# A change to a kernel

A Trainium2 kernel in Tile for eight cores. Each change is traced through the code before it is run; then its result is given, and at the end why.

## The inputs

From the reference program:

~~~python
kernel_name = 'mk_prb_d2_jaxref_r8_03e24e'
~~~

The reference program's inputs, by name, type and shape, before any split over the cores:

~~~text
L0_attn_x: bfloat16 [8, 256, 128]
L0_attn_Wq: bfloat16 [128, 128]
L0_attn_bq: bfloat16 [128]
L0_attn_Wk: bfloat16 [128, 128]
L0_attn_bk: bfloat16 [128]
L0_attn_Wv: bfloat16 [128, 128]
L0_attn_bv: bfloat16 [128]
L0_attn_Wo: bfloat16 [128, 128]
L0_attn_bo: bfloat16 [128]
L0_ffn_gate_w: bfloat16 [8, 128]
L0_ffn_experts_gate_up: bfloat16 [8, 352, 128]
L0_ffn_experts_down: bfloat16 [8, 128, 176]
L0_ffn_shared_gate_w: bfloat16 [352, 128]
L0_ffn_shared_up_w: bfloat16 [352, 128]
L0_ffn_shared_down_w: bfloat16 [128, 352]
L0_ffn_shared_expert_gate_w: bfloat16 [1, 128]
L1_attn_Wq: bfloat16 [128, 1024]
L1_attn_bq: bfloat16 [1024]
L1_attn_Wkv: bfloat16 [128, 256]
L1_attn_bkv: bfloat16 [256]
L1_attn_Wo: bfloat16 [1024, 128]
L1_ffn_wg_red: bfloat16 [16, 128]
L1_ffn_wg: bfloat16 [8, 16]
L1_ffn_w1: bfloat16 [8, 128, 512]
L1_ffn_b1: bfloat16 [8, 512]
L1_ffn_w2: bfloat16 [8, 512, 128]
L1_ffn_b2: bfloat16 [8, 128]
~~~

## The kernel

This version passes the check below.

~~~python
import math
from contextlib import ExitStack
import numpy as np
import concourse.bass as bass
from concourse import mybir
import ml_dtypes
AF = mybir.ActivationFunctionType
ALU = mybir.AluOpType
BF = mybir.dt.bfloat16
HF = mybir.dt.float16
F32 = mybir.dt.float32
I32 = mybir.dt.int32
AX = mybir.AxisListType
EN = mybir.EngineType
NEG = -1.0e30
CAP = 64
NDYN = 3
NS = (8 + NDYN) * CAP
def input_shard_spec():
    return {"L0_attn_x": (("core_a", "core_b", "hbm"), None, None)}
class _Table:
    def __init__(self):
        self.parts, self.at, self.n = [], {}, 0
    def add(self, name, a, kind="f16"):
        a = np.asarray(a, np.float32)
        full = np.zeros((128, a.shape[1]), np.float32)
        full[: a.shape[0]] = a
        if kind == "f16":
            bits = full.astype(np.float16).view(np.uint16)
        elif kind == "bf16":
            bits = full.astype(ml_dtypes.bfloat16).view(np.uint16)
        else:
            bits = full.view(np.uint16)
        self.at[name] = (self.n, bits.shape[1], kind)
        self.parts.append(bits)
        self.n += bits.shape[1]
        if self.n % 2:
            self.parts.append(np.zeros((128, 1), np.uint16))
            self.n += 1
    def array(self):
        return np.ascontiguousarray(np.concatenate(self.parts, 1)).view(np.float16)
    def views(self, tile):
        dts = {"f16": HF, "bf16": BF, "f32": F32}
        out = {}
        for k, (o, n, kind) in self.at.items():
            ap = tile[:, o:o + n]
            out[k] = ap if kind == "f16" else ap.bitcast(dts[kind])
        return out
def _tables():
    p = np.arange(128)
    ta = _Table()
    eye = np.eye(128, dtype=np.float32)
    ta.add("ident", eye)
    ta.add("nident", -eye)
    h = np.arange(16)
    i, j = h % 4, h // 4
    ta.add("hm", (p[:, None] // 8 == h), "f32")
    ta.add("aug", (p[:, None] == 32 * j + 8 * ((i + 1) % 4)), "f32")
    tb = _Table()
    q, k = p[:, None], p[None, :]
    tb.add("mask_qk", np.where(k <= q, 0.0, NEG), "bf16")
    tb.add("mask_kq", np.where(q <= k, 0.0, NEG), "bf16")
    tb.add("ones", np.ones((128, 128)))
    tb.add("triu", (q < k))
    pos = np.arange(256, dtype=np.float32)[:, None]
    inv = np.exp(-math.log(10000.0) * np.arange(0, 128, 2, dtype=np.float32) / 128).astype(np.float32)
    ang = pos * inv[None, :]
    pe = np.zeros((256, 128), np.float32)
    pe[:, 0::2] = np.sin(ang)
    pe[:, 1::2] = np.cos(ang)
    tb.add("peT", np.ascontiguousarray(pe.T))
    e = np.arange(8)
    tb.add("lte", (e[:, None] < e[None, :]))
    tb.add("lti", (e[:, None] <= e[None, :]))
    tb.add("lt64", 64.0 * (e[:, None] < e[None, :]))
    tb.add("eidx", e[:, None])
    tb.add("iota64", np.broadcast_to(64.0 * np.arange(1, 4), (128, 3)))
    tb.add("offs", np.concatenate([0.0 * e, 64.0 * e, 512.0 - 64.0 - 64.0 * e])[None, :])
    tb.add("rev", np.broadcast_to(8.0 - e, (128, 8)))
    tb.add("iotab", np.broadcast_to(np.array([0, 1, 2, 99]), (128, 4)))
    tb.add("slot", p[:, None] + 128.0 * np.arange(6)[None, :], "f32")
    tb.add("iota", np.broadcast_to(np.arange(NS), (128, NS)))
    return ta, tb
def kernel(tc, ins, outs):
    nc = tc.nc
    out = outs[0]
    V, S_, G, T = nc.vector, nc.scalar, nc.gpsimd, nc.tensor
    ta, tb = _tables()
    ta_d = nc.inline_tensor(ta.array(), name="ta")
    tb_d = nc.inline_tensor(tb.array(), name="tb")
    with (
        nc.allow_non_contiguous_dma(reason="small weights"),
        nc.allow_low_precision(reason="16-bit operands"),
        tc.sbuf_pool(name="w", bufs=1) as wp,
        tc.sbuf_pool(name="work", bufs=2) as kp,
        tc.psum_pool(name="ps_s", bufs=2) as ps_s,
        tc.psum_pool(name="ps_st", bufs=2) as ps_st,
        tc.psum_pool(name="ps_o", bufs=1) as ps_o,
        tc.psum_pool(name="ps_m", bufs=3) as ps_m,
        ExitStack() as stack,
    ):
        stack.enter_context(tc.manual_schedule(engines={EN.PE, EN.Activation, EN.DVE, EN.SP, EN.Pool}))
        cnt = [0]
        def sb(shape, dt=BF, name=None, pool=wp, **kw):
            cnt[0] += 1
            return pool.tile(list(shape), dt, name=name or f"t{cnt[0]}", **kw)
        def pm(shape, dt=F32, pool=ps_m, tag="m"):
            cnt[0] += 1
            return pool.tile(list(shape), dt, name=f"pm{cnt[0]}", tag=tag)
        def mm(o, l, r, start=False):
            T.matmul(o, l, r, start=start, stop=True, skip_group_check=True)
        def col(ap):
            return ap.rearrange("(o c) -> o c", o=1)
        x_in = sb([128, 2, 128], name="x_in")
        tat = sb([128, ta.n], HF, name="tat")
        w0 = sb([128, 4, 128], name="w0")
        rg = sb([9, 128], name="rg")
        rb = sb([2, 128], name="rb")
        rc_ = sb([11, 128], name="rc_")
        bo = sb([1, 128], name="bo")
        guT = sb([128, 2816], name="guT")
        sgu = sb([128, 2, 3, 128], name="sgu")
        sdn = sb([128, 352], name="sdn")
        nc.sync.dma_start(out=x_in[:], in_=ins["L0_attn_x"][0].rearrange("(p t) c -> p t c", t=2))
        nc.scalar.dma_start(out=tat[:], in_=ta_d[:])
        nc.sync.dma_start(out=w0[:, 1, :], in_=ins["L0_attn_Wk"][:, :])
        nc.scalar.dma_start(out=w0[:, 0, :], in_=ins["L0_attn_Wq"][:, :])
        nc.gpsimd.dma_start(out=rb[0:1, :], in_=col(ins["L0_attn_bq"]))
        nc.gpsimd.dma_start(out=rb[1:2, :], in_=col(ins["L0_attn_bk"]))
        nc.gpsimd.dma_start(out=rg[8:9, :], in_=ins["L0_ffn_shared_expert_gate_w"][:, :])
        nc.sync.dma_start(out=rg[0:8, :], in_=ins["L0_ffn_gate_w"][:, :])
        S_.preload_act_table_set("silu_and_others")
        nc.sync.dma_start_transpose(out=guT[:], in_=ins["L0_ffn_experts_gate_up"].rearrange("e i h -> (e i) h"))
        nc.sync.dma_start(out=w0[:, 2, :], in_=ins["L0_attn_Wv"][:, :])
        for w, nm in enumerate(("shared_gate_w", "shared_up_w")):
            src = ins["L0_ffn_" + nm][:, :]
            nc.sync.dma_start(out=sgu[:, w], in_=bass.AP(tensor=src.tensor, offset=src.offset,
                                                         ap=[[128, 128], [112 * 128, 3], [1, 128]]))
        nc.sync.dma_start(out=sdn[:], in_=ins["L0_ffn_shared_down_w"][:, :])
        nc.sync.dma_start(out=w0[:, 3, :], in_=ins["L0_attn_Wo"][:, :])
        nc.sync.dma_start(out=rc_[0:2, :], in_=ins["L1_attn_bkv"].rearrange("(h d) -> h d", d=128))
        nc.sync.dma_start(out=rc_[2:3, :], in_=col(ins["L0_attn_bv"]))
        nc.sync.dma_start(out=rc_[3:11, :], in_=ins["L1_attn_bq"].rearrange("(h d) -> h d", d=128))
        dnr = ins["L0_ffn_experts_down"].rearrange("e h i -> (e h) i")
        dA = sb([128, 8, 128], name="dA")
        dB = sb([128, 7, 128], name="dB")
        dC = sb([128, 8, 128], name="dC")
        nc.sync.dma_start_transpose(out=dA[:].rearrange("p e h -> p (e h)"), in_=dnr[:, 0:128])
        A = ta.views(tat)
        ident, nident = A["ident"], A["nident"]
        eps = sb([128, 1], F32, name="eps")
        V.memset(eps[:], 1e-5)
        junk = sb([128, 256], HF, name="junk")
        V.memset(junk[:].bitcast(F32), 0.0)
        mhalf = sb([128, 2], F32, name="mhalf")
        V.memset(mhalf[:], -0.5)
        onesb = sb([1, 128], HF, name="onesb")
        V.memset(onesb[:], 1.0)
        mx = sb([128, 4, 2, 128], HF, name="mx")
        V.memset(mx[:].bitcast(F32), 0.0)
        v0 = sb([128, 2, 16, 9], HF, name="v0")
        V.memset(v0[:, :, :, 8:9], 1.0)
        obank = ps_o.tile([128, 512], F32, name="obank", tag="o")
        fill = [True]
        def warm(n, bank=None):
            for _ in range(n):
                if bank is None:
                    mm(obank[:, 384:512], junk[:, 0:128], junk[:, 128:256], start=fill[0])
                    fill[0] = False
                else:
                    mm(bank[:], junk[:, 0:128], junk[:, 128:256], start=True)
        warm(32)
        def stats(src, tag):
            st = sb([128, 2, 6], F32, name=f"st{tag}")
            mv = sb([128, 2, 2], F32, name=f"mv{tag}")
            for t in range(2):
                V.bn_stats(st[:, t, :], src[:, t, :])
            for t in range(2):
                V.bn_aggr(mv[:, t, :], st[:, t, :])
            return mv
        def normalise(src, mv, rs, tag, dst):
            xn = sb([128, 2, 128], HF, name=f"xn{tag}")
            for t in range(2):
                V.tensor_scalar(xn[:, t, :], src[:, t, :], mv[:, t, 0:1], rs[:, t:t + 1], ALU.subtract, ALU.mult)
            pt = pm([128, 2, 128], HF)
            for t in range(2):
                T.transpose(pt[:, t, :], xn[:, t, :], ident)
            V.tensor_copy(dst, pt[:])
            return xn
        mv0 = stats(x_in, "0")
        rs0 = sb([128, 2], F32, name="rs0")
        ve0 = sb([128, 2], F32, name="ve0")
        V.tensor_scalar(ve0[:], mv0[:, :, 1], 1e-5, None, ALU.add)
        G.tensor_tensor(rs0[:], ve0[:], mhalf[:], ALU.pow)
        identb = sb([128, 128], name="identb")
        V.tensor_copy(identb[:], ident)
        xnT = sb([128, 256], HF, name="xnT")
        xn = normalise(x_in, mv0, rs0, "0", xnT[:].rearrange("c (t p) -> c t p", t=2))
        pgw = pm([128, 9])
        mm(pgw[:], rg[:], ident[0:9, 0:9], start=True)
        gwT = sb([128, 9], name="gwT")
        S_.copy(gwT[:], pgw[:])
        pb0 = pm([128, 2])
        mm(pb0[:], rb[:], ident[0:2, 0:2], start=True)
        b0 = sb([128, 2], F32, name="b0")
        S_.copy(b0[:], pb0[:])
        warm(4)
        hh = sb([128, 4, 12, CAP], HF, name="hh")
        pq = pm([128, 256])
        mm(pq[:], w0[:, 0, :], xnT[:], start=True)
        pk = pm([128, 256])
        mm(pk[:], w0[:, 1, :], xnT[:], start=True)
        qT0 = sb([128, 256], HF, name="qT0")
        kT0 = sb([128, 256], HF, name="kT0")
        kx = sb([128, 16, 256], HF, name="kx")
        V.tensor_scalar(qT0[:], pq[:], b0[:, 0:1], None, ALU.add)
        S_.activation(kT0[:], pk[:], AF.Identity, bias=b0[:, 1:2])
        pl = pm([128, 2, 9])
        for t in range(2):
            mm(pl[:, t, :], xnT[:, t * 128:(t + 1) * 128], gwT[:], start=(t == 0))
        warm(18)
        lg = sb([128, 2, 9], F32, name="lg")
        S_.copy(lg[:], pl[:])
        def mask_k(eng, i, j):
            h = 4 * j + i
            eng.tensor_scalar(kx[:, h, :], kT0[:], A["hm"][:, h:h + 1], A["aug"][:, h:h + 1], ALU.mult, ALU.add)
        heads = [(i, j) for i in range(4) for j in range(4)]
        for n in range(2):
            mask_k(V, *heads[n])
        for n in range(2, 16):
            mask_k(G, *heads[n])
        sc0 = 1.0 / math.sqrt(8.0)
        po = obank[:, 0:288].rearrange("p (t h d) -> p t h d", t=2, h=16)
        on = sb([128, 2, 16, 8], HF, name="on")
        qm = sb([128, 4, 256], HF, name="qm")
        def l0_s(i, j):
            pss = ps_s.tile([128, 2, 256], F32, name=f"s{i}{j}", tag="s")
            for qt in range(2):
                mm(pss[:, qt, :], qT0[:, qt * 128:(qt + 1) * 128], kx[:, 4 * j + i, :], start=(qt == 0))
            return pss
        def l0_m(i, j, pss):
            V.reduce_max(mx[:, i, :, 32 * j + 8 * ((i + 1) % 4)], pss[:], axis=AX.X)
        def l0_neg(i):
            pn = pm([128, 256])
            mm(pn[:], ident, qT0[:], start=True)
            for qt in range(2):
                mm(pn[:, qt * 128:(qt + 1) * 128], mx[:, i, qt, :], nident)
            S_.copy(qm[:, i, :], pn[:])
        pTs = {}
        def l0_exp(i, j):
            pst = ps_st.tile([128, 2, 256], F32, name=f"st{i}{j}", tag="st")
            for kt in range(2):
                mm(pst[:, kt, :], kx[:, 4 * j + i, kt * 128:(kt + 1) * 128], qm[:, i, :], start=(kt == 0))
            pT = sb([128, 2, 256], name=f"pT{i}{j}", pool=kp, tag="pT", bufs=3)
            S_.activation(pT[:], pst[:], AF.Exp, scale=sc0)
            pTs[i, j] = pT
        def l0_pv(i, j):
            h = 4 * j + i
            pT = pTs.pop((i, j))
            for qt in range(2):
                for kt in range(2):
                    mm(po[:, qt, h, :], pT[:, kt, qt * 128:(qt + 1) * 128], v0[:, kt, h, :],
                       start=((i, j) == heads[0] and qt == 0 and kt == 0))
        def l0_norm(i):
            rec = sb([128, 2, 4], F32, name=f"rec{i}")
            V.reciprocal(rec[:], po[:, :, i::4, 8])
            V.tensor_tensor(on[:, :, i::4, :], po[:, :, i::4, 0:8], rec[:].unsqueeze(3).to_broadcast([128, 2, 4, 8]), ALU.mult)
        suT = sb([128, 2, 3, 128], name="suT")
        dS = sb([128, 3, 128], name="dS")
        def shared_T(dst, src):
            p = pm([128, 3, 128], BF)
            for j in range(3):
                T.transpose(p[:, j, :], src(j), identb[:])
            S_.copy(dst, p[:])
        hT = sb([128, 15, 256], HF, name="hT")
        sg = sb([128, 15, 256], HF, name="sg")
        xw = sb([128, 9, 256], HF, name="xw")
        def up(o, which, c, src):
            if c < 8:
                e = c
                mm(o[:, :], guT[:, e * 352 + 176 * which:e * 352 + 176 * which + 128], src(e), start=True)
            elif c < 12:
                for s in range(2):
                    e = 2 * (c - 8) + s
                    f = e * 352 + 176 * which + 112
                    mm(o[64 * s:64 * s + 64, :], guT[:, f:f + 64], src(e), start=True)
            else:
                mm(o[:, :], suT[:, which, c - 12, :], src(8), start=True)
        PAIRS = [(0, 2), (2, 2), (4, 2), (6, 2), (8, 2), (10, 2), (12, 2), (14, 1)]
        def ffn_g(p):
            c, n = PAIRS[p]
            pg = pm([128, n, 256], pool=ps_st, tag="st")
            for s in range(n):
                up(pg[:, s, :], 0, c + s, lambda e: xnT[:])
            S_.activation(sg[:, c:c + n, :], pg[:], AF.Silu)
        def ffn_u(p):
            c, n = PAIRS[p]
            pu = pm([128, n, 256])
            for s in range(n):
                up(pu[:, s, :], 1, c + s, lambda e: xw[:, e, :])
            V.tensor_tensor(hT[:, c:c + n, :], sg[:, c:c + n, :], pu[:], ALU.mult)
        def down(pa, p):
            c0, n = PAIRS[p]
            for c in range(c0, c0 + n):
                for t in range(2):
                    ts = slice(t * 128, (t + 1) * 128)
                    if c < 8:
                        l, r = hT[0:112, c, ts], dA[0:112, c, :]
                    elif c < 12:
                        l, r = hT[:, c, ts], dB[:, 2 * (c - 8), :]
                    else:
                        k = 112 if c < 14 else 128
                        l, r = hT[0:k, c, ts], dS[0:k, c - 12, :]
                    mm(pa[:, t, :], l, r)
        top = sb([128, 2, 8], F32, name="top")
        for t in range(2):
            V.max(top[:, t, :], lg[:, t, 0:8])
        ex = sb([128, 2, 9], F32, name="ex")
        V.tensor_copy(ex[:, :, 8:9], lg[:, :, 8:9])
        V.tensor_tensor(ex[:, :, 0:8], lg[:, :, 0:8], top[:, :, 0:1].to_broadcast([128, 2, 8]), ALU.subtract)
        th = sb([128, 2, 9], F32, name="th")
        S_.activation(th[:], ex[:], AF.Tanh, scale=0.5)
        msk = sb([128, 2, 8], F32, name="msk")
        V.tensor_tensor(msk[:], lg[:, :, 0:8], top[:, :, 1:2].to_broadcast([128, 2, 8]), ALU.is_ge)
        s00 = l0_s(0, 0)
        l0_m(0, 0, s00)
        num = sb([128, 2, 9], F32, name="num")
        V.tensor_scalar(num[:], th[:], 1.0, None, ALU.add)
        den = sb([128, 2, 8], F32, name="den")
        V.tensor_scalar(den[:], th[:, :, 0:8], -1.0, 1.0, ALU.mult, ALU.add)
        V.reciprocal(den[:], den[:])
        s01 = l0_s(0, 1)
        ffn_g(0)
        ffn_g(1)
        l0_m(0, 1, s01)
        ee = sb([128, 2, 8], F32, name="ee")
        V.tensor_tensor(ee[:], num[:, :, 0:8], den[:], ALU.mult)
        wt = sb([128, 2, 9], HF, name="wt")
        V.tensor_scalar(wt[:, :, 8:9], num[:, :, 8:9], 0.5, None, ALU.mult)
        ssum = sb([128, 2], F32, name="ssum")
        V.reduce_sum(ssum[:], ee[:], axis=AX.X)
        V.tensor_tensor(ee[:], ee[:], msk[:], ALU.mult)
        V.reciprocal(ssum[:], ssum[:])
        s02 = l0_s(0, 2)
        ffn_g(2)
        V.tensor_tensor(wt[:, :, 0:8], ee[:], ssum[:].unsqueeze(2).to_broadcast([128, 2, 8]), ALU.mult)
        l0_m(0, 2, s02)
        s03 = l0_s(0, 3)
        ffn_g(3)
        shared_T(suT[:, 0], lambda j: sgu[:, 0, j, :])
        pwt = pm([9, 2, 128], HF)
        for t in range(2):
            T.transpose(pwt[:, t, :], wt[:, t, :], ident)
        wT = sb([9, 256], HF, name="wT")
        S_.copy(wT[:], pwt[:].rearrange("e t n -> e (t n)"))
        wd = tc.dram_tile([9, 256], HF, name="wd")
        wb = sb([128, 9, 256], HF, name="wb")
        nc.sync.dma_start(out=wd[:, :], in_=wT[:])
        nc.sync.dma_start(out=wb[:], in_=wd[:, :].partition_broadcast(128))
        nc.sync.dma_start_transpose(out=dB[:].rearrange("p e h -> p (e h)"), in_=bass.AP(
            tensor=dnr.tensor, offset=dnr.offset + 112, ap=[[176, 896], [1, 128]]))
        nc.sync.dma_start_transpose(out=dC[:].rearrange("p e h -> p (e h)"), in_=dnr[:, 48:176])
        for e in range(9):
            G.tensor_tensor(xw[:, e, :], xnT[:], wb[:, e, :], ALU.mult)
        l0_m(0, 3, s03)
        s10 = l0_s(1, 0)
        ffn_g(4)
        l0_m(1, 0, s10)
        pv = pm([128, 2, 128])
        for t in range(2):
            mm(pv[:, t, :], xnT[:, t * 128:(t + 1) * 128], w0[:, 2, :], start=(t == 0))
        S_.copy(v0[:, :, :, 0:8], pv[:].rearrange("p t (h d) -> p t h d", d=8))
        s11 = l0_s(1, 1)
        l0_neg(0)
        l0_m(1, 1, s11)
        ffn_g(5)
        s12 = l0_s(1, 2)
        ffn_g(6)
        l0_m(1, 2, s12)
        ffn_g(7)
        s13 = l0_s(1, 3)
        l0_m(1, 3, s13)
        S_.preload_act_table_set("natural_log_exp_and_others")
        shared_T(suT[:, 1], lambda j: sgu[:, 1, j, :])
        nc.sync.dma_start(out=bo[:], in_=col(ins["L0_attn_bo"]))
        wgr = sb([16, 128], name="wgr")
        nc.sync.dma_start(out=wgr[:], in_=ins["L1_ffn_wg_red"][:, :])
        wg = sb([8, 16], name="wg")
        nc.sync.dma_start(out=wg[:], in_=ins["L1_ffn_wg"][:, :])
        tbt = sb([128, tb.n], HF, name="tbt")
        nc.sync.dma_start(out=tbt[:], in_=tb_d[:])
        B = tb.views(tbt)
        wkv1 = sb([128, 256], name="wkv1")
        nc.sync.dma_start(out=wkv1[:], in_=ins["L1_attn_Wkv"][:, :])
        wq1 = sb([128, 1024], name="wq1")
        nc.sync.dma_start(out=wq1[:], in_=ins["L1_attn_Wq"][:, :])
        wo1 = sb([128, 8, 128], name="wo1")
        nc.sync.dma_start(out=wo1[:], in_=ins["L1_attn_Wo"].rearrange("(h d) e -> d h e", d=128))
        b1s = sb([8, 512], name="b1s")
        nc.sync.dma_start(out=b1s[:], in_=ins["L1_ffn_b1"][:, :])
        b2f = sb([8, 128], name="b2f")
        nc.sync.dma_start(out=b2f[:], in_=ins["L1_ffn_b2"][:, :])
        w1 = sb([128, 8, 512], name="w1")
        nc.sync.dma_start(out=w1[:], in_=ins["L1_ffn_w1"].rearrange("e c f -> c e f"))
        w2 = sb([128, 8, 4, 128], name="w2")
        nc.sync.dma_start(out=w2[:], in_=ins["L1_ffn_w2"].rearrange("e (p k) c -> p e k c", k=4))
        prc = pm([128, 11])
        mm(prc[:], rc_[:], ident[0:11, 0:11], start=True)
        bc = sb([128, 11], F32, name="bc")
        S_.copy(bc[:], prc[:])
        bk1 = sb([128, 1], F32, name="bk1")
        S_.mul(bk1[:], bc[:, 0:1], 1.0 / math.sqrt(128.0))
        bkv1, bv0, bq1 = bc[:, 0:2], bc[:, 2:3], bc[:, 3:11]
        G.tensor_copy(dB[64:128, 0:7:2, :], dC[64:128, 1:8:2, :])
        P1 = sb([128, 8, 512], HF, name="P1")
        peq = sb([128, 8, 256], HF, name="peq")
        for h in range(8):
            G.tensor_scalar(peq[:, h, :], B["peT"], bq1[:, h:h + 1], None, ALU.add)
        G.memset(P1[:, :, 0:128], 0.0)
        vw = sb([128, 2, 8, 128], HF, name="vw")
        E64 = sb([8, 12, CAP], HF, name="E64")
        G.tensor_copy(E64[:, 0:8, :], ident[0:8, 0:8].unsqueeze(2).to_broadcast([8, 8, CAP]))
        pa = None
        l0_m(*heads[8], l0_s(*heads[8]))
        for n, (i, j) in enumerate(heads):
            if n < 7:
                l0_m(*heads[9 + n], l0_s(*heads[9 + n]))
            l0_exp(i, j)
            if n < 8:
                if n == 2:
                    shared_T(dS[:], lambda j: sdn[:, 112 * j:112 * j + 128])
            if n in (1, 5, 9):
                l0_neg(1 + n // 4)
            if n == 7:
                pa = pm([128, 2, 128], pool=ps_s, tag="s")
                mm(pa[:, 0, :], onesb[:], bo[:], start=True)
                mm(pa[:, 1, :], onesb[:], bo[:])
            if 7 <= n < 15:
                ffn_u(n - 7)
            if n >= 9:
                down(pa, n - 9)
            if n > 1:
                l0_pv(*heads[n - 2])
            if n in (6, 10, 14):
                l0_norm(n // 4 - 1)
            if n == 6:
                wgf = sb([8, 16], F32, name="wgf")
                ss = sb([8, 1], F32, name="ss")
                V.tensor_tensor(wgf[:], wg[:], wg[:], ALU.mult)
                V.reduce_sum(ss[:], wgf[:], axis=AX.X)
                V.tensor_scalar(ss[:], ss[:], 1e-8, None, ALU.max)
            if n == 8:
                S_.activation(ss[:], ss[:], AF.Ln)
                S_.activation(ss[:], ss[:], AF.Exp, scale=-0.5)
                wgu = sb([8, 16], HF, name="wgu")
                V.tensor_scalar(wgu[:], wg[:], ss[:], None, ALU.mult)
            if n == 10:
                pgu = pm([16, 8])
                mm(pgu[:], wgu[:], ident[0:8, 0:8], start=True)
                wguT = sb([16, 8], HF, name="wguT")
                V.tensor_copy(wguT[:], pgu[:])
            if n == 12:
                pgm = pm([128, 8])
                mm(pgm[:], wgr[:], wguT[:], start=True)
                gm = sb([128, 8], HF, name="gm")
                V.tensor_copy(gm[:], pgm[:])
        l0_pv(*heads[14])
        down(pa, 7)
        l0_pv(*heads[15])
        l0_norm(3)
        fb = pm([128, 128])
        warm(8, fb)
        pot = pm([128, 2, 128], HF)
        oT = sb([128, 2, 128], HF, name="oT")
        for t in range(2):
            T.transpose(pot[:, t, :], on[:, t].rearrange("p h d -> p (h d)"), ident)
        S_.activation(oT[:, 0, :], pot[:, 0, :], AF.Identity, bias=bv0)
        V.tensor_scalar(oT[:, 1, :], pot[:, 1, :], bv0, None, ALU.add)
        warm(3, fb)
        x1 = sb([128, 2, 128], F32, name="x1")
        st1 = sb([128, 2, 6], F32, name="st1")
        mv1 = sb([128, 2, 2], F32, name="mv1")
        for t in range(2):
            mm(pa[:, t, :], oT[:, t, :], w0[:, 3, :])
        for t in range(2):
            V.tensor_tensor(x1[:, t, :], pa[:, t, :], x_in[:, t, :], ALU.add)
        for t in range(2):
            V.bn_stats(st1[:, t, :], x1[:, t, :])
        for t in range(2):
            V.bn_aggr(mv1[:, t, :], st1[:, t, :])
        warm(24, fb)
        rs1 = sb([128, 2], F32, name="rs1")
        ve1 = sb([128, 2], F32, name="ve1")
        S_.activation(ve1[:], mv1[:, :, 1], AF.Ln, bias=eps[:])
        S_.activation(rs1[:], ve1[:], AF.Exp, scale=-0.5)
        ynT = sb([128, 256], HF, name="ynT")
        yn = sb([128, 2, 128], HF, name="yn")
        for t in range(2):
            V.tensor_scalar(yn[:, t, :], x1[:, t, :], mv1[:, t, 0:1], rs1[:, t:t + 1], ALU.subtract, ALU.mult)
        pyn = pm([128, 2, 128], HF)
        for t in range(2):
            T.transpose(pyn[:, t, :], yn[:, t, :], ident)
        warm(4, fb)
        S_.copy(ynT[:, 0::2], pyn[:, 0, :])
        V.tensor_copy(ynT[:, 1::2], pyn[:, 1, :])
        qT = sb([128, 8, 256], HF, name="qT")
        k1 = sb([128, 256], HF, name="k1")
        v1 = sb([128, 256], HF, name="v1")
        sc1 = 1.0 / math.sqrt(128.0)
        def q_pair(h, on_act):
            pq1 = pm([128, 2, 256])
            for s in range(2):
                mm(pq1[:, s, :], wq1[:, (h + s) * 128:(h + s + 1) * 128], ynT[:], start=(s == 0))
            if on_act:
                mm(pq1[:], ident, peq[:, h:h + 2, :])
                S_.copy(qT[:, h:h + 2, :], pq1[:])
            else:
                V.tensor_tensor(qT[:, h:h + 2, :], peq[:, h:h + 2, :], pq1[:], ALU.add)
        GR = [(1, 0, 2), (1, 2, 2), (0, 0, 4), (1, 4, 2), (1, 6, 2), (0, 4, 4)]
        nm = sb([128, 16], F32, name="nm")
        rsum = sb([128, 16], F32, name="rsum")
        rcp = sb([128, 16], F32, name="rcp")
        dg = sb([128, 16, 128], HF, name="dg")
        Pq = sb([128, 6, 512], HF, name="Pq")
        ss_ = {}
        def gcol(g):
            return sum(n for _, _, n in GR[:g])
        def scores(g):
            qt, h0, n = GR[g]
            w = 512 // n
            pool, tag = ((ps_s, "s"), (ps_st, "st"))[g % 2]
            pss = pm([128, n, w], pool=pool, tag=tag)
            for s in range(n):
                mm(pss[:, s, :], qT[:, h0 + s, qt * 128:qt * 128 + 128], k1[:, 0:w], start=(s == 0))
            mm(pss[:, :, w - 128:w], ident, B["mask_qk"].unsqueeze(1).to_broadcast([128, n, 128]))
            ss_[g] = pss
        def rowmax(g):
            c, n = gcol(g), GR[g][2]
            V.reduce_max(nm[:, c:c + n], ss_[g][:], axis=AX.X, negate=True)
        def expo(g):
            c, n = gcol(g), GR[g][2]
            w = 512 // n
            for s in range(n):
                S_.activation(Pq[:, g, s * w:(s + 1) * w], ss_[g][:, s, :], AF.Exp, bias=nm[:, c + s:c + s + 1],
                              accum_out=rsum[:, c + s:c + s + 1])
        def recip(g):
            c, n = gcol(g), GR[g][2]
            V.reciprocal(rcp[:, c:c + n], rsum[:, c:c + n])
            for s in range(n):
                G.tensor_scalar(dg[:, c + s, :], ident, rcp[:, c + s:c + s + 1], None, ALU.mult)
        pts = {}
        def turn(g):
            qt, h0, n = GR[g]
            c, w = gcol(g), 512 // n
            pt = pm([128, n, w])
            for s in range(n):
                for kt in range(w // 128):
                    o = w - 128 * (kt + 1)
                    lo = s * w + kt * 128
                    mm(pt[:, s, o:o + 128], Pq[:, g, lo:lo + 128], dg[:, c + s, :], start=(s == 0 and kt == 0))
            pts[g] = pt
        def turned(g, on_act):
            qt, h0, n = GR[g]
            src = pts[g][:]
            if qt == 0:
                dst = P1[:, h0:h0 + 4, 256:384]
            else:
                base = P1[:, h0:h0 + 2, 128:256]
                dst = bass.AP(tensor=base.tensor, offset=base.offset, ap=[base.ap[0], [512, 2], [256, 2], [1, 128]])
                src = src.rearrange("p s (b q) -> p s b q", b=2)
            (S_.copy if on_act else V.tensor_copy)(dst, src)
        def l1_vw(kt, hf, on_act):
            pvw = pm([128, 512])
            mm(pvw[:], v1[:, kt * 128:(kt + 1) * 128], wo1[:, hf * 4:hf * 4 + 4, :].rearrange("d h e -> d (h e)"),
               start=True)
            (S_.copy if on_act else V.tensor_copy)(vw[:, kt, hf * 4:hf * 4 + 4, :], pvw[:].rearrange("p (h e) -> p h e", e=128))
        acc = obank[:, 0:256].rearrange("p (t c) -> p t c", t=2)
        first = [True]
        def l1_pv(h):
            for t in range(2):
                mm(acc[:, t, :], P1[:, h, 256 + t:512:2], vw[:, 0, h, :], start=first[0])
                first[0] = False
                mm(acc[:, t, :], P1[:, h, t:256:2], vw[:, 1, h, :])
        pk1 = pm([128, 256])
        mm(pk1[:], wkv1[:, 0:128], ynT[:], start=True)
        mm(pk1[:], ident, B["peT"])
        S_.activation(k1[:], pk1[:], AF.Identity, bias=bk1[:], scale=sc1)
        q_pair(0, True)
        q_pair(2, False)
        pl1 = pm([128, 2, 8], pool=ps_s, tag="s")
        for t in range(2):
            mm(pl1[:, t, :], ynT[:, t::2], gm[:], start=(t == 0))
        m1 = sb([128, 2], F32, name="m1")
        V.reduce_max(m1[:], pl1[:], axis=AX.X)
        l1 = sb([128, 2, 8], F32, name="l1")
        scores(0)
        q_pair(4, True)
        V.tensor_tensor(l1[:], pl1[:], m1[:].unsqueeze(2).to_broadcast([128, 2, 8]), ALU.subtract)
        rowmax(0)
        scores(1)
        pv1 = pm([128, 256])
        mm(pv1[:], wkv1[:, 128:256], ynT[:], start=True)
        S_.activation(v1[:], pv1[:], AF.Identity, bias=bkv1[:, 1:2])
        rev = B["rev"].unsqueeze(1).to_broadcast([128, 2, 8])
        ohr = sb([128, 2, 8], HF, name="ohr")
        V.scalar_tensor_tensor(ohr[:], l1[:], 0.0, rev, ALU.is_ge, ALU.mult)
        rowmax(1)
        om = sb([128, 2], HF, name="om")
        V.reduce_max(om[:], ohr[:], axis=AX.X)
        q_pair(6, False)
        expo(0)
        scores(2)
        oh = sb([128, 2, 8], HF, name="oh")
        V.tensor_tensor(oh[:], om[:].unsqueeze(2).to_broadcast([128, 2, 8]), rev, ALU.is_equal)
        rowmax(2)
        l1_vw(0, 0, True)
        expo(1)
        pcn = pm([8, 1])
        for t in range(2):
            mm(pcn[:], oh[:, t, :], B["ones"][:, 0:1], start=(t == 0))
        scores(3)
        recip(0)
        rowmax(3)
        cmp = sb([8, 3], HF, name="cmp")
        V.tensor_tensor(cmp[:], B["iota64"][0:8, :], pcn[:].to_broadcast([8, 3]), ALU.is_lt)
        recip(1)
        nb = sb([8, 1], HF, name="nb")
        V.reduce_sum(nb[:], cmp[:], axis=AX.X)
        expo(2)
        turn(0)
        scores(4)
        turned(0, False)
        rowmax(4)
        e1 = sb([128, 2, 8], F32, name="e1")
        S_.activation(e1[:], l1[:], AF.Exp)
        expo(3)
        prk = pm([128, 2, 3, 8])
        for t in range(2):
            mm(prk[:, t], onesb[:], B["offs"][0:1, :], start=(t == 0))
            mm(prk[:, t, 0, :], B["triu"], oh[:, t, :])
        mm(prk[:, 1, 0, :], B["ones"], oh[:, 0, :])
        for t in range(2):
            mm(prk[:, t, 2, :], nb[:].to_broadcast([8, 128]), B["lt64"][0:8, :])
        recip(2)
        px = sb([128, 2, 3, 8], F32, name="px")
        V.tensor_tensor(px[:], prk[:], oh[:].unsqueeze(2).to_broadcast([128, 2, 3, 8]), ALU.mult)
        turn(1)
        scores(5)
        turned(1, False)
        pr = sb([128, 2, 3], F32, name="pr")
        V.reduce_sum(pr[:], px[:], axis=AX.X)
        l1_vw(1, 0, True)
        expo(4)
        recip(3)
        ps = sb([128, 2], F32, name="ps")
        V.scalar_tensor_tensor(ps[:], pr[:, :, 0], 64.0, pr[:, :, 2], ALU.is_ge, ALU.mult)
        V.tensor_tensor(pr[:, :, 1], pr[:, :, 0], pr[:, :, 1], ALU.add)
        V.tensor_tensor(ps[:], ps[:], pr[:, :, 1], ALU.add)
        rowmax(5)
        pbs = pm([8, 2])
        mm(pbs[:, 0:1], B["lte"][0:8, :], nb[:], start=True)
        mm(pbs[:, 1:2], B["lti"][0:8, :], nb[:])
        turn(2)
        turned(2, True)
        expo(5)
        bs = sb([8, 2], F32, name="bs")
        V.tensor_copy(bs[:], pbs[:])
        D = sb([128, 2, NS], HF, name="D")
        psh = sb([128, 2], HF, name="psh")
        V.tensor_copy(psh[:], ps[:])
        Eg = sb([8, 4], HF, name="Eg")
        V.tensor_scalar(Eg[:], B["iotab"][0:8, :], bs[:, 0:1], None, ALU.is_ge)
        recip(4)
        E = sb([8, 4], HF, name="E")
        V.scalar_tensor_tensor(E[:], B["iotab"][0:8, :], bs[:, 1:2], Eg[:], ALU.is_lt, ALU.mult)
        for t in range(2):
            V.tensor_scalar(D[:, t, :], B["iota"], ps[:, t:t + 1], None, ALU.is_equal)
        ppb = pm([128, 2, 128])
        for t in range(2):
            mm(ppb[:, t, :], psh[:, t:t + 1].to_broadcast([128, 128]), ident, start=(t == 0))
        pbc = sb([128, 256], HF, name="pbc")
        S_.copy(pbc[:], ppb[:].rearrange("p t n -> p (t n)"))
        pei = pm([1, 4])
        mm(pei[:], B["eidx"][0:8, :], E[:], start=True)
        ei = sb([1, 4], I32, name="ei")
        V.tensor_copy(ei[:], pei[:])
        turn(3)
        turned(3, False)
        V.tensor_copy(E64[:, 8:12, :], E[:].unsqueeze(2).to_broadcast([8, 4, CAP]))
        l1_vw(0, 1, True)
        S_.preload_act_table_set("gelu_and_others")
        xg = sb([128, NS], HF, name="xg")
        def gather(lo, hi):
            pxg = pm([128, hi - lo])
            for t in range(2):
                mm(pxg[:], yn[:, t, :], D[:, t, lo:hi], start=(t == 0))
            V.tensor_copy(xg[:, lo:hi], pxg[:])
        for h in range(4):
            l1_pv(h)
        gather(0, 512)
        recip(5)
        turn(4)
        turned(4, False)
        l1_vw(1, 1, False)
        gather(512, NS)
        w1d = sb([128, NDYN, 512], name="w1d")
        w2d = sb([128, NDYN, 4, 128], name="w2d")
        for b in range(NDYN):
            e = nc.sync.value_load(ei[0:1, b:b + 1], min_val=0, max_val=7)
            nc.sync.dma_start(out=w1d[:, b, :], in_=ins["L1_ffn_w1"][bass.ds(e, 1)].rearrange("o c f -> c (o f)"))
            nc.sync.dma_start(out=w2d[:, b], in_=ins["L1_ffn_w2"][bass.ds(e, 1)].rearrange("o (p k) c -> p (o k) c", k=4))
        def w1k(b, k):
            return w1[:, b, k::4] if b < 8 else w1d[:, b - 8, k::4]
        def w2k(b, k):
            return w2[:, b, k, :] if b < 8 else w2d[:, b - 8, k, :]
        E64f = E64[:].rearrange("e b s -> e (b s)")
        y = sb([128, 6, 128], HF, name="y")
        DT = sb([128, 6, 256], HF, name="DT")
        def ffn1_up(b0_, n, m, k, pool, tag):
            ph = pm([128, n * CAP], pool=pool, tag=tag)
            mm(ph[:], b1s[:, k::4], E64f[:, b0_ * CAP:(b0_ + n) * CAP], start=True)
            for b in range(b0_, b0_ + m):
                mm(ph[:, (b - b0_) * CAP:(b - b0_ + 1) * CAP], w1k(b, k), xg[:, b * CAP:(b + 1) * CAP])
            S_.activation(hh[:, k, b0_:b0_ + n, :].rearrange("p b s -> p (b s)"), ph[:], AF.Gelu)
        def ffn1_bias(py, b0_, n):
            for j in range(n // 2):
                lo = (b0_ + 2 * j) * CAP
                mm(py[:, j, :], E64f[:, lo:lo + 128], b2f[:], start=(j == 0))
        def ffn1_down(py, b0_, m, k):
            for b in range(b0_, b0_ + m):
                h = 64 * (b % 2)
                mm(py[h:h + 64, (b - b0_) // 2, :], hh[:, k, b, :], w2k(b, k))
        def slots(j):
            return G.tensor_scalar(DT[:, j, :], pbc[:], B["slot"][:, j:j + 1], None, ALU.is_equal)
        s1 = sb([128, 2], F32, name="s1")
        sc = sb([128, 2], F32, name="sc")
        V.reduce_sum(s1[:], e1[:], axis=AX.X)
        for j in range(6):
            hold = slots(j)
        V.reciprocal(sc[:], s1[:])
        ffn1_up(0, 8, 8, 0, ps_s, "s")
        ffn1_up(0, 8, 8, 1, ps_s, "s")
        turn(5)
        turned(5, False)
        for h in range(4, 6):
            l1_pv(h)
        ffn1_up(0, 8, 8, 2, ps_st, "st")
        pyA = pm([128, 4, 128])
        ffn1_bias(pyA, 0, 8)
        ffn1_down(pyA, 0, 8, 0)
        ffn1_up(0, 8, 8, 3, ps_st, "st")
        for h in range(6, 8):
            l1_pv(h)
        xs = sb([128, 2, 128], F32, name="xs")
        V.tensor_tensor(xs[:], acc[:], x1[:], ALU.add)
        ffn1_up(8, 4, NDYN, 0, ps_s, "s")
        ffn1_down(pyA, 0, 8, 1)
        ffn1_up(8, 4, NDYN, 1, ps_s, "s")
        ffn1_down(pyA, 0, 8, 2)
        ffn1_up(8, 4, NDYN, 2, ps_st, "st")
        ffn1_up(8, 4, NDYN, 3, ps_st, "st")
        ffn1_down(pyA, 0, 8, 3)
        V.tensor_copy(y[:, 0:4, :], pyA[:])
        pyB = pm([128, 2, 128])
        ffn1_bias(pyB, 8, 4)
        for k in range(4):
            ffn1_down(pyB, 8, NDYN, k)
        S_.copy(y[:, 4:6, :], pyB[:])
        pcb = pm([128, 2, 128])
        mine = sb([128, 2, 128], name="mine")
        for t in range(2):
            for j in range(4):
                mm(pcb[:, t, :], DT[:, j, t * 128:(t + 1) * 128], y[:, j, :], start=(t == 0 and j == 0))
        for t in range(2):
            for j in range(4, 6):
                mm(pcb[:, t, :], DT[:, j, t * 128:(t + 1) * 128], y[:, j, :])
        for t in range(2):
            V.scalar_tensor_tensor(mine[:, t, :], pcb[:, t, :], sc[:, t:t + 1], xs[:, t, :], ALU.mult, ALU.add)
        stack.close()
        tc.hold_ready_signals([list(range(8))], behind=hold.ins)
        every = sb([128, 8, 2, 128], name="every")
        ev = every[:].rearrange("p r t c -> p r (t c)")
        mi = mine[:].rearrange("p t c -> p (t c)")
        with tc.collective(replica_groups=[list(range(8))], shared_outs=[ev], sems=1) as co:
            (recv,) = co.sems
            co.remote_dma_broadcast_einops(ev, mi, remote_sem=recv, repeat="R p f -> S p R f")
            co.wait_inc(recv, 16, acquire=[ev])
        nc.sync.dma_start(out=out.rearrange("r (p t) c -> p r t c", t=2), in_=every[:])
~~~

## The check

Each version is built for the chip and then run in the instruction-level simulator with its race detector on. The run must end, and the outputs must be finite and agree with the reference within bounds. A version can fail by a data race, a semaphore race, a deadlock, NaN or inf, wrong values, a read of memory that it has not written, or a refusal by the build. The simulator fills memory that was never written with NaN and refuses most reads of bytes that still belong to an earlier tile. Tile gives a tile its slot at its first write; tiles of one tag take their slots in the order in which the code first writes them, while other ready work may be reordered; a deadlock over slots is found when the kernel is built.

## Change 1, to the kernel above

~~~diff
--- before.py
+++ after.py
@@ -488,7 +488,7 @@
             V.bn_stats(st1[:, t, :], x1[:, t, :])
         for t in range(2):
             V.bn_aggr(mv1[:, t, :], st1[:, t, :])
-        warm(24, fb)
+        warm(36, fb)
         rs1 = sb([128, 2], F32, name="rs1")
         ve1 = sb([128, 2], F32, name="ve1")
         S_.activation(ve1[:], mv1[:, :, 1], AF.Ln, bias=eps[:])
@@ -519,8 +519,6 @@
         GR = [(1, 0, 2), (1, 2, 2), (0, 0, 4), (1, 4, 2), (1, 6, 2), (0, 4, 4)]
         nm = sb([128, 16], F32, name="nm")
         rsum = sb([128, 16], F32, name="rsum")
-        rcp = sb([128, 16], F32, name="rcp")
-        dg = sb([128, 16, 128], HF, name="dg")
         Pq = sb([128, 6, 512], HF, name="Pq")
         ss_ = {}
         def gcol(g):
@@ -543,21 +541,22 @@
             for s in range(n):
                 S_.activation(Pq[:, g, s * w:(s + 1) * w], ss_[g][:, s, :], AF.Exp, bias=nm[:, c + s:c + s + 1],
                               accum_out=rsum[:, c + s:c + s + 1])
-        def recip(g):
+        def scale(g, eng):
             c, n = gcol(g), GR[g][2]
-            V.reciprocal(rcp[:, c:c + n], rsum[:, c:c + n])
+            w = 512 // n
             for s in range(n):
-                G.tensor_scalar(dg[:, c + s, :], ident, rcp[:, c + s:c + s + 1], None, ALU.mult)
+                p = Pq[:, g, s * w:(s + 1) * w]
+                eng.tensor_scalar(p, p, rsum[:, c + s:c + s + 1], None, ALU.divide)
         pts = {}
         def turn(g):
-            qt, h0, n = GR[g]
-            c, w = gcol(g), 512 // n
-            pt = pm([128, n, w])
+            n = GR[g][2]
+            w = 512 // n
+            pt = pm([128, n, w], HF)
             for s in range(n):
                 for kt in range(w // 128):
                     o = w - 128 * (kt + 1)
                     lo = s * w + kt * 128
-                    mm(pt[:, s, o:o + 128], Pq[:, g, lo:lo + 128], dg[:, c + s, :], start=(s == 0 and kt == 0))
+                    T.transpose(pt[:, s, o:o + 128], Pq[:, g, lo:lo + 128], ident)
             pts[g] = pt
         def turned(g, on_act):
             qt, h0, n = GR[g]
@@ -619,11 +618,11 @@
         for t in range(2):
             mm(pcn[:], oh[:, t, :], B["ones"][:, 0:1], start=(t == 0))
         scores(3)
-        recip(0)
+        scale(0, V)
         rowmax(3)
         cmp = sb([8, 3], HF, name="cmp")
         V.tensor_tensor(cmp[:], B["iota64"][0:8, :], pcn[:].to_broadcast([8, 3]), ALU.is_lt)
-        recip(1)
+        scale(1, V)
         nb = sb([8, 1], HF, name="nb")
         V.reduce_sum(nb[:], cmp[:], axis=AX.X)
         expo(2)
@@ -641,7 +640,7 @@
         mm(prk[:, 1, 0, :], B["ones"], oh[:, 0, :])
         for t in range(2):
             mm(prk[:, t, 2, :], nb[:].to_broadcast([8, 128]), B["lt64"][0:8, :])
-        recip(2)
+        scale(2, G)
         px = sb([128, 2, 3, 8], F32, name="px")
         V.tensor_tensor(px[:], prk[:], oh[:].unsqueeze(2).to_broadcast([128, 2, 3, 8]), ALU.mult)
         turn(1)
@@ -651,7 +650,7 @@
         V.reduce_sum(pr[:], px[:], axis=AX.X)
         l1_vw(1, 0, True)
         expo(4)
-        recip(3)
+        scale(3, V)
         ps = sb([128, 2], F32, name="ps")
         V.scalar_tensor_tensor(ps[:], pr[:, :, 0], 64.0, pr[:, :, 2], ALU.is_ge, ALU.mult)
         V.tensor_tensor(pr[:, :, 1], pr[:, :, 0], pr[:, :, 1], ALU.add)
@@ -670,7 +669,7 @@
         V.tensor_copy(psh[:], ps[:])
         Eg = sb([8, 4], HF, name="Eg")
         V.tensor_scalar(Eg[:], B["iotab"][0:8, :], bs[:, 0:1], None, ALU.is_ge)
-        recip(4)
+        scale(4, V)
         E = sb([8, 4], HF, name="E")
         V.scalar_tensor_tensor(E[:], B["iotab"][0:8, :], bs[:, 1:2], Eg[:], ALU.is_lt, ALU.mult)
         for t in range(2):
@@ -698,7 +697,7 @@
         for h in range(4):
             l1_pv(h)
         gather(0, 512)
-        recip(5)
+        scale(5, V)
         turn(4)
         turned(4, False)
         l1_vw(1, 1, False)
~~~

### Trace

1. The diff in order.
 - `warm(24, fb)` becomes `warm(36, fb)`: twelve more PE matmuls into `fb`, PSUM tag "m".
 - `rcp` [128,16] F32 and `dg` [128,16,128] HF leave pool `w`.
 - `recip(g)` becomes `scale(g, eng)`: an in-place divide of `Pq[:, g, ...]` by `rsum[:, c+s]`.
 - `turn(g)`: `pt` changes from F32 to HF, and the diagonal matmul becomes `T.transpose(..., ident)`.
 - Six call sites: `recip(0..5)` become `scale` on V, V, G, V, V, V, at the same places.

2. The extra warm matmuls. `fb = pm([128, 128])` takes an "m" slot at its first write in `warm(8, fb)`. Later uses are `warm(3, fb)`, `warm(36, fb)` and `warm(4, fb)`. Each matmul has `start=True`, reads `junk` (memset at the top) and writes 512 bytes per partition of one bank. Does an engine read `fb`? No line does. Are the other tiles live in the tag a problem? `pot` is first written after `fb`, and `pyn` after the 36 matmuls; that makes three tiles in three slots. `pa` lives in tag "s". The next "m" tile after these is `pk1`, written after `warm(4, fb)`, the last use of `fb`. All writes of `fb` come from one engine, and the Trainium skill's tensor-engine page states that matmuls start and complete in program order. Twelve more change the time only.

3. Removed names. `rcp` is written and read only inside `recip`; `dg` only in `recip` and `turn`. All six `recip` calls are replaced. In `turn`, `qt`, `h0` and `c` were used for unpacking and `dg`; the new body uses only `n` and `w`. `turned` unpacks `GR[g]` itself. No name is left without a definition, and SBUF use falls by about 4 KiB per partition.

4. Who writes `Pq` and `rsum` before each `scale`? By code order: `expo(0)`, `expo(1)`, then `scale(0, V)`, `scale(1, V)`; `expo(2)`, `turn(0)`, `expo(3)`, `scale(2, G)`, `turn(1)`, `expo(4)`, `scale(3, V)`, `turn(2)`, `expo(5)`, `scale(4, V)`, `turn(3)`, `scale(5, V)`, `turn(4)`, `turn(5)`. Every `scale(g)` follows `expo(g)` and precedes `turn(g)`. Group 0 is (1,0,2): c=0, w=256, slices 0:256 and 256:512, columns rsum 0 and 1. Group 2 is (0,0,4): c=4, w=128, four slices, columns 4..7. Group 5 is (0,4,4): gcol = 2+2+4+2+2 = 12, columns 12..15. The columns end at 16, the width of `rsum`. All bytes are written by the activation and its `accum_out`.

5. Ordering of the new read-modify-write. `expo` is ACT writing `Pq[:, g]`; `scale` on V or G reads and writes the same bytes; PE then reads them. Tile tracks RAW, WAR and WAW through these tile views and emits the semaphores, including the one from `accum_out` to the pointer scalar. Does `manual_schedule` remove that? The same context already carries the ACT to V edge through `rsum` and the ACT to PE edge through `Pq`, both as plain tile accesses. With group 2 on G, PE waits on Pool instead of on ACT and Pool. No hand-written wait was removed.

6. Does in-place work on the engine? Source and destination are the identical address range and dtype, step 1. The skill's Vector page warns of partially overlapping operands in the two-port mode: port 1 writes the second half while port 0 reads the first. Here each element is written to the place it was read from, so neither half reaches bytes that the other still has to read. On Pool, core k serves its own 16 partitions and the scalar is per partition, so no other core's bytes enter.

7. Is the divide legal? `eng.tensor_scalar(p, p, scalar, None, ALU.divide)` has an HF SBUF stream, an fp32 [P,1] pointer and fp32 computation inside. The start partition is 0 throughout, so the quadrant clause is not met. The DVE has divide operations, by the Vector page's account of Reciprocal. For Pool the Trainium skill does not say that `divide` is offered; the kernel does run `ALU.pow` there on `rs0`. `scale(2, G)` touches no PSUM. A refusal remains possible there, with no printed line pointing to one. The operand order is stream divided by scalar, which is the wanted P/sum.

8. The transpose. `pt = pm([128, n, w], HF)` is 512 × 2 = 1024 bytes, inside one bank. `T.transpose(pt[:, s, o:o+128], Pq[:, g, lo:lo+128], ident)` has HF in, HF identity and HF out, so the input dtype is kept as the PSUM page asks. Each output is 128 columns at an even offset, step 1: every pair is an aligned word, so each element lands in its place. First trip, g=0, s=0, kt=0: o=128, lo=0; kt=1: o=0, lo=128; s=1: lo=256 and 384. For g=2: w=128, kt=0, o=0, lo=0,128,256,384. All 512 columns are written once.

9. Does clearing the bank's bits on each transpose lose earlier blocks? The PSUM page says bits are cleared, not data, and that transposes overwrite without accumulating. Four transposes in a bank keep their data. Could the bits mislead a later tile in that slot? The next group there opens with a `start=True` matmul, for example `mm(prk[:, t], ..., start=(t == 0))` or `gather`'s first, which clears them; later "m" tiles do the same.

10. The reader `turned`: `src` is HF PSUM to `P1` in HF, by V or ACT, at shapes [128,4,128] or the `b q` split. HF PSUM reads at element alignment are allowed. The meaning is unchanged: formerly out[k,q] = sum over q' of Pq[q',k]·diag(1/sum); now the transpose of P/sum.

11. Values. The row maximum is subtracted, so P ≤ 1, and the row sum is at least about 1; no zero divisor and no inf. Masked entries are 0 and stay 0. The rounding of P/sum to fp16 replaces that of 1/sum to fp16, with similar error.

12. Stall over slots. The "m" tiles are first written in the same order as before, and `pt`'s only reader is `turned(g)`, with no other "m" tile first written in between. V now waits at `scale(0)` for `expo(0)`, as the old reciprocal did. `scale(5, V)` needs `expo(5)`, which needs `rowmax(5)`, earlier on V, and `scores(5)`, earlier on PE. Each wait goes back to an earlier line, so no cycle forms.

13. Weighing. No read lacks a writer, every bank fits, and the ordering follows tile accesses. The riskiest new access is the in-place divide of `Pq`, closed by `eng.tensor_scalar(p, p, ...)` lying between `expo(g)` and `turn(g)` with identical ranges. The residual doubt is the builder's view of `divide` on Pool. The forecast is that the version passes.

Verdict before the run: it passes the check (chance of passing: 77 in 100).

### Result

The version was refused by the build.

~~~text
AssertionError: tensor_scalar on nc.gpsimd: op0=divide and op1=bypass must each be one of bypass, add, subtract, mult, max, min, is_equal, is_gt, is_ge, is_le, is_lt, the Pool engine's TENSOR_SCALAR op set (neuron-cc: NCC_IXCG966 "Instruction engine check failed (Pool)"; a bit-vector op pair is a Vector-engine-only form there, NCC_IBIR766). not_equal and the bit-vector ops run on nc.vector.tensor_scalar; divide, pow, mod and abs_max on neither engine's tensor_scalar
~~~

## Trying a fix

The message refuses `op0=divide` in a `tensor_scalar` on `nc.gpsimd` and adds that `divide` is on neither engine's `tensor_scalar`. The line is `eng.tensor_scalar(p, p, rsum[:, c + s:c + s + 1], None, ALU.divide)`, set by change 1. `scale(2, G)` is the Pool call; likely it alone drew this text, yet the same line serves `V` for groups 0, 1, 3, 4 and 5, so moving group 2 to `V` would cure nothing. Step 7 doubted Pool only. The old `recip` took a reciprocal on `V` and multiplied by it. A repair can supply 1/sum in `rsum[:, c:c + n]` and an in-place multiply, which both engines offer. Only `scale(g)` reads those columns after `expo(g)`, so the reciprocal can overwrite them and `rcp` and `dg` stay removed.

~~~diff
--- before.py
+++ after.py
@@ -544,8 +544,9 @@
         def scale(g, eng):
             c, n = gcol(g), GR[g][2]
+            V.reciprocal(rsum[:, c:c + n], rsum[:, c:c + n])
             w = 512 // n
             for s in range(n):
                 p = Pq[:, g, s * w:(s + 1) * w]
-                eng.tensor_scalar(p, p, rsum[:, c + s:c + s + 1], None, ALU.divide)
+                eng.tensor_scalar(p, p, rsum[:, c + s:c + s + 1], None, ALU.mult)
         pts = {}
         def turn(g):
~~~

`mult` is in the set the message lists, and `V.reciprocal(den[:], den[:])` already runs in place. The reciprocal follows `expo(g)` and precedes the multiplies of its group as plain tile accesses, on Pool too, so the edges are tracked. The groups use disjoint columns of `rsum`, 16 in all. The remaining risk is that the refusal hid a fault in the fp16 transposes of `turn`; their form matches `pot` and `pyn`, and each tile takes 1024 bytes per partition. A pass is likely. Chance of passing: 88 in 100.

The patched version passed the check.

The run confirms that reciprocal plus `ALU.mult` cures the refusal and that the fp16 transposes hid no second fault; the patched version was not run on a chip. It gives up the single divide, and group 2's multiplies on `G` now wait for a reciprocal on `V`. "moving group 2 to `V` would cure nothing" rests on the message's text: no run tested it, and `scale(0, V)` came earlier without being reported.

## Why change 1 failed

The deciding rule is the one that the build's message states: an ALU operation is legal only within the set of the instruction and engine that carry it. Before the change, `recip` kept to that rule, with `V.reciprocal` for 1/sum and `ALU.mult` in the `tensor_scalar` on `G`. The scaled value P·(1/sum) is the intended one up to rounding.

On a chip. The build refuses this version, so no program exists and nothing reaches a chip.

The trace in hindsight. Step 7 went wrong. It says "The DVE has divide operations, by the Vector page's account of Reciprocal" and "the kernel does run `ALU.pow` there on `rs0`". The first takes an ALU stage's operation inside Reciprocal for an op of `tensor_scalar`. The second takes a `tensor_tensor` for support of another instruction: the printed line is `G.tensor_tensor(rs0[:], ve0[:], mhalf[:], ALU.pow)`, with a whole tile `mhalf` of -0.5 built for it, where a scalar would have served. That awkward form, and the old `recip`, were hints that the scalar form is not offered. No printed `tensor_scalar` in the passing kernel uses `divide` or `pow`. Step 13 kept the doubt as residual, but only for Pool; V was closed as legal.

Step 6's in-place argument and steps 8 to 10 on the transposes fit the patched version, which keeps both.

To carry over. When a change gives `tensor_scalar` an ALU operation that no passing `tensor_scalar` on that engine uses, check it against that instruction's own set; the same operation in `tensor_tensor` or inside reciprocal does not show that it is allowed.
